# Gated cross-attention followed by a gated top-two mixture of experts

A Trainium2 kernel in raw Bass, and a series of changes to it. Each change is traced through the code, then its result is given.

The kernel runs 32 batches in chunks of four: it normalises `x`, projects and rotates queries and keys, forms softmax attention over 16 heads, adds the gated result to `x_sb`, and then routes rows to two of eight experts. SP moves data and stacks the bf16 parts of queries and keys, PE does matmuls and transposes, the Activation engine does exponentials and copies out of PSUM, DVE does statistics, maxima and residuals, and Pool does powers and low-order parts. Each engine unrolls its own loop over `b`, working some batches ahead or behind, with `c, u = b // CH, b % CH` choosing the per-chunk steps. The eight PSUM banks have named roles, among them `SMALL` (bank 5), `HB` (bank 6) and `PR` (bank 7), which several steps share. Ordering between engines comes from counted semaphores, mostly one count per batch, chunk or group, and DMA loads count 16 each.

## The inputs

The reference program's inputs, by name, type and shape:

~~~text
x: float32 [32, 128, 128]
ctx_1024: float32 [32, 128, 128]
g_xattn: float32 [1]
g_ffn: float32 [1]
L0_xattn_Wq_w: float32 [128, 128]
L0_xattn_Wq_b: float32 [128]
L0_xattn_Wk_w: float32 [128, 128]
L0_xattn_Wk_b: float32 [128]
L0_xattn_Wv_w: float32 [128, 128]
L0_xattn_Wv_b: float32 [128]
L0_xattn_Wo_w: float32 [128, 128]
L0_xattn_Wo_b: float32 [128]
L0_ffn_norm_scale: float32 [128]
L0_ffn_w_router: float32 [8, 128]
L0_ffn_w_up: float32 [8, 704, 128]
L0_ffn_w_down: float32 [8, 128, 352]
~~~

## The kernel

This version passes the check below. Parts that the changes do not touch are left out, as marked.

~~~python
import concourse.bass as bass
import numpy as np
from concourse import mybir
from contextlib import ExitStack
F32 = mybir.dt.float32
BF16 = mybir.dt.bfloat16
U32 = mybir.dt.uint32
I32 = mybir.dt.int32
ALU = mybir.AluOpType
ACT = mybir.ActivationFunctionType
AX = mybir.AxisListType
B, S, D = 32, 128, 128
NH, DK = 16, 8
NI = NH // 2
E, H = 8, 352
CH = 4
NCH = B // CH
CT = CH * S
COMBO_Q = (0, 0, 0, 1, 1, 2)
COMBO_K = (0, 1, 2, 0, 1, 0)
SLOT = 8
NMAX = 2
ROWS = DK * SLOT - NMAX
STACKED = 16 * 2 * len(COMBO_Q)
HC = -(-H // 128)
EW = 2 * H + HC * D
CAP = B * S + 128
TRASH = E * CAP
TILE_BITS = (TRASH // 128).bit_length()
SLOTS = 128 * 2 ** TILE_BITS
YR = 4
R = 8
NT = -(-(2 * B * S + E * 127) // 128)
NT += -NT % R
RW = 132
NCA = 3 * 128
WARM1, WARM2 = 24, 12
PAD_ROW = 2 * B * S
SCORE_SCALE = float(1.0 / np.sqrt(np.float32(DK)))
def counts(value):
    return not isinstance(value, int) or value > 0
def apart(eng, sem):
    eng.sem_inc(sem, 1)
class Chain:
    def __init__(self, eng, sem, base):
        self.eng, self.sem, self.base, self.n = eng, sem, base, 0
    def link(self, ins):
        self.n += 1
        ins.then_inc(self.sem, 1)
        self.eng.wait_ge(self.sem, self.base + self.n)
def flamingo(nc, x, ctx_in, gates, consts, wqk, bqk, wv, bvb, wo, bob, nscale, wr, wup, wdn, tokrow, out):
    ctx = ExitStack()
    with ctx:
        def sb(name, shape, dt=F32):
            return ctx.enter_context(nc.sbuf_tensor(name, shape, dt))
        def sem(name):
            return ctx.enter_context(nc.semaphore(name))
        slots_dram = nc.dram_tensor("slots_dram", [SLOTS, RW], F32, kind="Internal").ap()
        result_dram = nc.dram_tensor("result_dram", [2 * B * S, D], F32, kind="Internal").ap()
# ... lines 60 to 72 left out
        warm = sb("warm", [128, 512], BF16)
        gate_sb = sb("gate_sb", [128, 2])
        ns_sb = sb("ns_sb", [128, 1])
        wr_sb = sb("wr_sb", [128, E])
# ... lines 77 to 132 left out
        bank = [ctx.enter_context(nc.psum_tensor(f"bank{i}", [128, 512], F32)) for i in range(8)]
        SB, STB, PVB, SMALL, HB, PR = bank[0:2], bank[2:4], bank[4], bank[5], bank[6], bank[7]
        PB = PR
        heads_ps = HB[:, :].rearrange("p (h d) -> p h d", h=NH)
        mT_ps = SMALL[0:NH, 256:384]
        NW0, NW1, NW2 = 3, 2, 5
        w_in, w2_in, zeroed, cast = sem("w_in"), sem("w2_in"), sem("zeroed"), sem("cast")
        x_in, ctx_in_ = [sem(f"x_in{n}") for n in range(4)], [sem("ctx_in0"), sem("ctx_in1")]
        c_in, g_in, d_warm = sem("c_in"), sem("g_in"), sem("d_warm")
        pe_cT, pe_q, pe_k, pe_bo, d_bo = map(sem, ("pe_cT", "pe_q", "pe_k", "pe_bo", "d_bo"))
        a_cT, a_hq, a_hk, a_mq, a_mk, a_v = map(sem, ("a_cT", "a_hq", "a_hk", "a_mq", "a_mk", "a_v"))
        d_rq, d_rk, p_lq, p_lk, d_mh = map(sem, ("d_rq", "d_rk", "p_lq", "p_lk", "d_mh"))
        stack_in = [sem("stack_in0"), sem("stack_in1")]
        m_in = [sem("m_in0"), sem("m_in1")]
        scattered = [sem("scattered0"), sem("scattered1")]
        pe_s, pe_st, pe_pv, pe_mT, pe_aT, pe_o = map(sem, ("pe_s", "pe_st", "pe_pv", "pe_mT", "pe_aT", "pe_o"))
        pe_xT, pe_v, pe_nT, pe_r, pe_pos = map(sem, ("pe_xT", "pe_v", "pe_nT", "pe_r", "pe_pos"))
        a_tg, a_xh, a_xT, a_exp, a_aT, a_xn, a_nT, a_e = map(
            sem, ("a_tg", "a_xh", "a_xT", "a_exp", "a_aT", "a_xn", "a_nT", "a_e"))
        d_max, d_mT, d_rc, d_on, d_x1, d_q = map(sem, ("d_max", "d_mT", "d_rc", "d_on", "d_x1", "d_q"))
        d_stat, d_ve, d_rs, d_stat2, d_ve2, d_t2, d_sc2, d_rt, d_top, d_m12, d_slot, d_sl, d_pr = map(
            sem, ("d_stat", "d_ve", "d_rs", "d_stat2", "d_ve2", "d_t2", "d_sc2", "d_rt", "d_top", "d_m12",
                  "d_slot", "d_sl", "d_pr"))
        a_oT, pe_heads, d_bn, d_sc, d_tp, d_fs, d_ntg = map(
            sem, ("a_oT", "pe_heads", "d_bn", "d_sc", "d_tp", "d_fs", "d_ntg"))
        d_mx, d_slf = sem("d_mx"), sem("d_slf")
        p_rs, p_k, p_rs2 = map(sem, ("p_rs", "p_k", "p_rs2"))
        d_mb, d_cg, d_zero, a_base = map(sem, ('d_mb', 'd_cg', 'd_zero', 'a_base'))
        out_sem, d_apart, p_apart, s_apart = map(sem, ("out_sem", "d_apart", "p_apart", "s_apart"))
        wf_in, padded = sem("wf_in"), [sem(f"padded{i}") for i in range(2)]
        pe_cnt, pe_ts, pe_tab, d_nt, d_ts, d_tab, d_tc = map(
            sem, ("pe_cnt", "pe_ts", "pe_tab", "d_nt", "d_ts", "d_tab", "d_tc"))
        tile_in = [sem(f"tile_in{r}") for r in range(R)]
        sent = [sem(f"sent{r}") for r in range(R)]
        f_x, f_up, f_hT, f_y = map(sem, ("f_x", "f_up", "f_hT", "f_y"))
        fa_x, fa_g, fa_y, fd_i, fd_h, fd_hT = map(sem, ("fa_x", "fa_g", "fa_y", "fd_i", "fd_h", "fd_hT"))
        back_in = [sem(f"back_in{r}") for r in range(YR)]
        d_o, d_o1 = sem("d_o"), sem("d_o1")
        d_rows = sem("d_rows")
        def tile_after(q, r, k):
            return q + (r + k) // R, (r + k) % R
        def is_tile(q, r):
            return not isinstance(q, int) or R * q + r < NT
        def there(n):
            return 0 <= n < NCH
        def real(b):
            return 0 <= b < B
        block = ctx.enter_context(nc.Block())
        @block.sync
        def _(sp):
            def load_x(n):
                sp.dma_start(x_sb[:, CH * n:CH * (n + 1), :], x[CH * n:CH * (n + 1), :, :].rearrange("b s d -> s b d"))\
                    .then_inc(x_in[n % 4], 16)
            def load_ctx(n):
                if n >= 2:
                    sp.wait_ge(pe_cT, n - 1)
                sp.dma_start(ctx_sb[:, n % 2, :, :], ctx_in[CH * n:CH * (n + 1), :, :].rearrange("b s d -> s b d"))\
                    .then_inc(ctx_in_[n % 2], 16)
            def stack(n, t, combos):
                for m in combos:
                    sp.dma_start((qs, ks)[t][m:128:SLOT, n % 2, :, :], parts[:, t, (COMBO_Q, COMBO_K)[t][m], :])\
                        .then_inc(stack_in[n % 2], 16)
            def stack_free(n):
                if n >= 2:
                    sp.wait_ge(pe_st, 16 * (n - 1))
            def stack_q_high(n):
                sp.wait_ge(a_hq, n + 1)
                stack(n, 0, (0, 1, 2))
            def stack_q_low(n):
                sp.wait_ge(a_mq, n + 1)
                stack(n, 0, (3, 4))
                sp.wait_ge(p_lq, n + 1)
                stack(n, 0, (5,))
            def stack_k_high(n):
                sp.wait_ge(a_hk, n + 1)
                stack(n, 1, (0, 3, 5))
            def stack_k_low(n):
                sp.wait_ge(a_mk, n + 1)
                stack(n, 1, (1, 4))
                sp.wait_ge(p_lk, n + 1)
                stack(n, 1, (2,))
            def maxima(b):
                sp.wait_ge(d_mT, b + 1)
                t0 = (b % CH) * S
                for part in range(NMAX):
                    row = ROWS + part
                    sp.dma_start(qs[row:128:64, b // CH % 2, :, t0:t0 + S], mTs[:, b % 2, part, :])\
                        .then_inc(m_in[b % 2], 16)
            def store(c):
                sp.wait_ge(d_o, c + 1)
                sp.dma_start(out[CH * c:CH * (c + 1), :, :].rearrange("b s d -> s b d"), x_sb[:, CH * c:CH * (c + 1), :])\
                    .then_inc(out_sem, 16)
# ... lines 225 to 250 left out
            for b in range(B):
# ... lines 252 to 255 left out
                if u == 2 and there(c + 4):
                    load_x(c + 4)
                    load_ctx(c + 4)
                if real(b + 1):
                    maxima(b + 1)
                if u == 0 and there(c + 1):
# ... lines 262 to 294 left out
            def fetch(c):
                if counts(c - YR + 1):
                    sp.wait_ge(d_o, c - YR + 1)
                sp.dma_start(yl[:, c % YR, :, :, :], result_dram[c * 2 * CT:(c + 1) * 2 * CT, :]
                             .rearrange("(b s k) d -> s b k d", s=S, k=2)).then_inc(back_in[c % YR], 16)
# ... lines 300 to 308 left out
        def _(pool):
            def power(n):
                pool.wait_ge(d_ve, n + 1)
                if n:
                    pool.wait_ge(a_xh, n)
                nc.gpsimd.tensor_tensor(rs[:, :], ve[:, :], mhalf[:, 0, :], ALU.pow).then_inc(p_rs, 1)
# ... lines 315 to 323 left out
            def low(n, t):
                pool.wait_ge((a_mq, a_mk)[t], n + 1)
                nc.gpsimd.tensor_tensor(parts[:, t, 2, :], r1[:, t, :], parts[:, t, 1, :], ALU.subtract)\
                    .then_inc((p_lq, p_lk)[t], 1)
            def power2(c):
                pool.wait_ge(d_ve2, c + 1)
                nc.gpsimd.tensor_tensor(rs2[:, c % 2, :, :], ve2[:, :, :], mhalf[:, :, :], ALU.pow).then_inc(p_rs2, 1)
# ... lines 331 to 351 left out
            pool.wait_ge(zeroed, 4)
            pool.wait_ge(c_in, 16 * NW0)
            rotate_k(0)
            power(1)
# ... lines 356 to 399 left out
        def _(act):
            def normalise(n):
                act.wait_ge(d_rs, n + 1)
                if n:
                    act.wait_ge(pe_xT, n)
                for k in range(CH):
                    last = nc.scalar.activation(xh[:, k, :], x_sb[:, CH * n + k, :], ACT.Identity,
                                                bias=nmr[:, k:k + 1], scale=rs[:, k:k + 1])
                last.then_inc(a_xh, 1)
            def transposed_x(n, ps):
                act.wait_ge(pe_xT, n + 1)
                if n:
                    act.wait_ge(d_q, n)
                nc.scalar.activation(xTs[:, :], ps[:, :], ACT.Copy).then_inc(a_xT, 1)
            def transposed_ctx(n, ps):
                act.wait_ge(pe_cT, n + 1)
                if n:
                    act.wait_ge(p_k, n)
                    act.wait_ge(pe_v, n)
                nc.scalar.activation(cTs[:, :], ps[:, :], ACT.Copy).then_inc(a_cT, 1)
            def high(n, t, ps):
                if n:
                    act.wait_ge(stack_in[(n - 1) % 2], STACKED * ((n - 1) // 2 + 1))
                act.wait_ge((pe_q, pe_k)[t], n + 1)
                nc.scalar.activation(parts[:, t, 0, :], ps[:, :], ACT.Identity, bias=bqk_sb[:, t:t + 1])\
                    .then_inc((a_hq, a_hk)[t], 1)
            def middle(n, t):
                act.wait_ge((d_rq, d_rk)[t], n + 1)
                nc.scalar.activation(parts[:, t, 1, :], r1[:, t, :], ACT.Copy).then_inc((a_mq, a_mk)[t], 1)
# ... lines 429 to 433 left out
                                     ACT.Copy).then_inc(a_v, 1)
            def exponent(b, g):
                act.wait_ge(pe_st, 4 * b + g + 1)
                if b:
                    act.wait_ge(pe_pv, 4 * (b - 1) + g + 1)
                nc.scalar.activation(pt[:, 4 * g:4 * g + 4, :], STB[g % 2][:, :].rearrange("p (h s) -> p h s", h=4),
                                     ACT.Exp, scale=SCORE_SCALE).then_inc(a_exp, 1)
            def heads_out(b):
                act.wait_ge(pe_pv, 4 * b + 4)
                if b:
                    act.wait_ge(pe_heads, b)
                nc.scalar.activation(oT[:, :, :].rearrange("p g s -> p (g s)"), PVB[:, :], ACT.Copy).then_inc(a_oT, 1)
            def attended(b):
                act.wait_ge(pe_aT, b + 1)
                if b:
                    act.wait_ge(pe_o, b)
                nc.scalar.activation(onT[:, :], SMALL[:, 0:D], ACT.Copy).then_inc(a_aT, 1)
            def rows(c, batches):
                act.wait_ge(d_sc2, c + 1)
                act.wait_ge(scattered[c % 2], 16 + 128 * (c // 2))
                for k in batches:
                    last = nc.scalar.activation(xr[:, c % 2, k, :, 0:D], x_sb[:, CH * c + k:CH * c + k + 1, :].to_broadcast([128, 2, D]),
                                                ACT.Identity, bias=nb2[:, k:k + 1], scale=rs2[:, c % 2, 1, k:k + 1])
                if CH - 1 in batches or c == NCH - 1:
                    last.then_inc(a_xn, 1)
            def rows_transposed(c):
                act.wait_ge(pe_nT, c + 1)
                if c:
                    act.wait_ge(pe_r, c)
                nc.scalar.activation(nTs[:, :], PR[:, :], ACT.Identity, scale=ns_sb[:, 0:1]).then_inc(a_nT, 1)
            def expert_exp(c):
                act.wait_ge(d_top, c + 1)
                nc.scalar.activation(ee[:, :, :], sub[:, :, :], ACT.Exp).then_inc(a_e, 1)
            def stack_k_first(combos):
                for m in combos:
                    act.dma_start(ks[m:128:SLOT, 0, :, :], parts[:, 1, COMBO_K[m], :]).then_inc(stack_in[0], 16)
            act.dma_start(con[:, 0:NCA], consts[:, 0:NCA]).then_inc(c_in, 16)
            act.dma_start(wqk_sb[:, :, :], wqk).then_inc(c_in, 16)
            act.dma_start(bqk_sb[:, :], bqk).then_inc(c_in, 16)
            act.dma_start(gate_sb[:, :], gates).then_inc(g_in, 16)
            normalise(0)
            act.wait_ge(g_in, 16)
            nc.scalar.activation(tg[:, :], gate_sb[:, :], ACT.Tanh).then_inc(a_tg, 1)
            transposed_x(0, HB)
            transposed_ctx(0, PR)
            act.wait_ge(c_in, 16 * NW0)
            high(0, 0, STB[0])
            high(0, 1, STB[1])
            middle(0, 0)
            middle(0, 1)
            act.wait_ge(zeroed, 2)
            act.wait_ge(a_hk, 1)
            stack_k_first((0, 3, 5))
            act.wait_ge(a_mk, 1)
            stack_k_first((1, 4))
            normalise(1)
            act.wait_ge(p_lk, 1)
            stack_k_first((2,))
            act.wait_ge(w2_in, 16 * NW2)
            values(0, SMALL)
            transposed_x(1, HB)
            transposed_ctx(1, PR)
            high(1, 0, HB)
            high(1, 1, PR)
            middle(1, 0)
            for b in range(B + CH + 1):
                c, u = b // CH, b % CH
                if real(b - 1):
                    heads_out(b - 1)
                if real(b):
                    exponent(b, 0)
                    exponent(b, 1)
                if u == 0 and there(c + 1):
                    middle(c + 1, 1)
                if u == 2 and there(c - 1):
                    rows(c - 1, (0, 1))
                if u == 3 and there(c - 1):
                    rows_transposed(c - 1)
                if real(b):
                    exponent(b, 2)
                if u == 0 and there(c + 1):
                    values(c + 1, PR)
                if u == 1 and there(c + 2):
                    transposed_x(c + 2, PR)
                if u == 2 and there(c + 2):
                    high(c + 2, 0, PR)
                if real(b - 1):
                    attended(b - 1)
                if u == 2 and there(c - 1) and c < NCH:
                    rows(c - 1, (2, 3))
                if u == 0 and there(c - 2):
                    expert_exp(c - 2)
                if real(b):
                    exponent(b, 3)
                if u == 0 and there(c + 2):
                    normalise(c + 2)
                if u == 1 and there(c + 2):
                    transposed_ctx(c + 2, PR)
                if u == 3 and there(c + 2):
                    high(c + 2, 1, PR)
                    middle(c + 2, 0)
            nc.scalar.activation(silu_table[:, :], tg[:, 0:1], ACT.Silu)
# ... lines 536 to 540 left out
            def base(b):
                nc.scalar.activation(x_sb[:, bass.ds(b, 1), :], x_sb[:, bass.ds(b, 1), :], ACT.Identity,
                                     bias=fbias[:, bass.ds(b, 1)], scale=fscale[:, bass.ds(b, 1)]).then_inc(a_base, 1)
# ... lines 544 to 581 left out
        def _(dve):
            def statistics(n):
                dve.wait_ge(x_in[n % 4], 16 * (n // 4 + 1))
                for k in range(CH):
                    last = nc.vector.bn_stats(st6[:, k, :], x_sb[:, CH * n + k, :])
                last.then_inc(d_stat, 1)
            def variance(n):
                dve.wait_ge(d_stat, 2 * n + 1)
                for k in range(CH):
                    last = nc.vector.bn_aggr(mv[:, k, :], st6[:, k, :])
                last.then_inc(d_stat, 1)
            def widen(n):
                dve.wait_ge(d_stat, 2 * n + 2)
                nc.vector.tensor_scalar(ve[:, :], mv[:, :, 1], 1e-5, None, ALU.add).then_inc(d_ve, 1)
            def shift(n):
                dve.wait_ge(p_rs, n + 1)
                nc.vector.scalar_tensor_tensor(nmr[:, :], mv[:, :, 0], -1.0, rs[:, :], ALU.mult, ALU.mult)\
                    .then_inc(d_rs, 1)
            def rotate_q(n):
                dve.wait_ge(a_xT, n + 1)
                if n:
                    dve.wait_ge(pe_q, n)
                for dst, tab in ((qa, cosT), (qb, sinT)):
                    last = nc.vector.tensor_tensor(dst[:, :].rearrange("p (k s) -> p k s", k=CH),
                                                   xTs[:, :].rearrange("p (k s) -> p k s", k=CH),
                                                   tab.unsqueeze(1).to_broadcast([128, CH, S]), ALU.mult)
                last.then_inc(d_q, 1)
            def remainder(n, t, ps):
                dve.wait_ge((a_hq, a_hk)[t], n + 1)
                if n:
                    dve.wait_ge((p_lq, p_lk)[t], n)
                nc.vector.scalar_tensor_tensor(r1[:, t, :], ps[:, :], bqk_sb[:, t:t + 1], parts[:, t, 0, :],
                                               ALU.add, ALU.subtract).then_inc((d_rq, d_rk)[t], 1)
# ... lines 615 to 621 left out
            def maximum_high(b):
                dve.wait_ge(pe_mT, b + 1)
                if b >= 2:
                    dve.wait_ge(m_in[b % 2], 32 * (b // 2))
                nc.vector.tensor_copy(mTs[:, b % 2, 0, :], mT_ps).then_inc(d_mh, 1)
            def maximum_low(b):
                dve.wait_ge(d_mh, b + 1)
                nc.vector.tensor_tensor(mTs[:, b % 2, 1, :], mT_ps, mTs[:, b % 2, 0, :], ALU.subtract).then_inc(d_mT, 1)
            def sums(b):
                dve.wait_ge(pe_heads, b + 1)
                nc.vector.reciprocal(rc[:, :], heads_ps[:, :, DK]).then_inc(d_rc, 1)
# ... lines 633 to 638 left out
            def add_attention(b):
                dve.wait_ge(pe_o, b + 1)
                dve.wait_ge(a_xh, b // CH + 1)
                nc.vector.scalar_tensor_tensor(x_sb[:, b, :], SMALL[:, D:2 * D], tg[:, 0:1], x_sb[:, b, :],
                                               ALU.mult, ALU.add).then_inc(d_x1, 1)
            def statistics1(b):
                dve.wait_ge(d_x1, b + 1)
                nc.vector.bn_stats(st6b[:, b % CH, :], x_sb[:, b, :]).then_inc(d_bn, 1)
            def statistics2(c):
# ... lines 648 to 654 left out
            def scales2(c):
                if c:
                    dve.wait_ge(a_xn, c)
                dve.wait_ge(p_rs2, c + 1)
                nc.vector.scalar_tensor_tensor(nb2[:, :], mv2[:, :, 0], -1.0, rs2[:, c % 2, 1, :], ALU.mult, ALU.mult)\
                    .then_inc(d_sc2, 1)
                nc.vector.tensor_scalar(fscale[:, CH * c:CH * c + CH], rs2[:, c % 2, 0, :], tg[:, 1:2], 1.0, ALU.mult, ALU.add)
                nc.vector.scalar_tensor_tensor(fbias[:, CH * c:CH * c + CH], mv2[:, :, 0], ntg[:, 0:1], rs2[:, c % 2, 0, :],
                                               ALU.mult, ALU.mult).then_inc(d_fs, 1)
# ... lines 664 to 670 left out
            def take_scores(c):
                dve.wait_ge(pe_r, c + 1)
                if c:
                    dve.wait_ge(a_e, c)
                nc.vector.tensor_copy(sc[:, :, :], HB[:, 0:CH * E].rearrange("p (k e) -> p k e", k=CH)).then_inc(d_sc, 1)
            def choose_values(c):
                dve.wait_ge(d_sc, c + 1)
                for k in range(CH):
                    last = nc.vector.max(top[:, k, :], sc[:, k, :])
                last.then_inc(d_mx, 1)
# ... lines 681 to 696 left out
            def take_positions(c):
                dve.wait_ge(pe_pos, c + 1)
                nc.vector.tensor_tensor(tp[:, :, :], HB[:, 64:64 + CH * E].rearrange("p (k e) -> p k e", k=CH), ebase4,
                                        ALU.add).then_inc(d_tp, 1)
# ... lines 701 to 707 left out
            def place(c):
                dve.wait_ge(d_sl, c + 1)
                nc.vector.tensor_tensor(carry[:, :], carry[:, :], cs[:, :], ALU.add)
                nc.vector.tensor_reduce(slf[:, :, :], tm[:, :, :, :], AX.X, ALU.add).then_inc(d_slf, 1)
            def place_numbers(c):
                dve.wait_ge(d_slf, c + 1)
                nc.vector.tensor_copy(slu[:, c % 2, :, :], slf[:, :, :].rearrange("p a k -> p k a")).then_inc(d_slot, 1)
            def probabilities(c, step):
                if step == 0:
                    dve.wait_ge(a_e, c + 1)
                    nc.vector.tensor_reduce(sume[:, :], ee[:, :, :], AX.X, ALU.add).then_inc(d_pr, 1)
                if step == 1:
                    dve.wait_ge(d_pr, 2 * c + 1)
                    nc.vector.reciprocal(rsum[:, :], sume[:, :]).then_inc(d_pr, 1)
                if step == 2:
                    dve.wait_ge(d_pr, 2 * c + 2)
                    nc.vector.scalar_tensor_tensor(xr[:, c % 2, :, :, D + 1], ee[:, :, 0:2], tg[:, 1:2],
                                                   rsum[:, :].unsqueeze(2).to_broadcast([128, CH, 2]), ALU.mult, ALU.mult)\
                        .then_inc(d_cg, 1)
# ... lines 727 to 739 left out
            widen(1)
            dve.wait_ge(c_in, 16 * NW0)
            rotate_q(0)
            remainder(0, 0, STB[0])
            remainder(0, 1, STB[1])
            shift(1)
            dve.wait_ge(w_in, 16 * NW1)
# ... lines 747 to 766 left out
            for g in range(4):
                maximum(1, g)
            remainder(1, 0, HB)
            remainder(1, 1, PR)
            for b in range(B + CH + 2):
                c, u = b // CH, b % CH
                if real(b + 2):
                    maximum(b + 2, 0)
                if real(b + 1):
                    maximum_high(b + 1)
                    maximum_low(b + 1)
                if real(b + 2):
                    maximum(b + 2, 1)
                if u == 0 and there(c - 2):
                    choose_values(c - 2)
                if real(b - 1):
                    sums(b - 1)
                if u == 0 and there(c + 2) and c:
                    shift(c + 2)
                if u == 1 and there(c - 2):
                    place_rows(c - 2)
                if real(b - 1):
                    divide(b - 1)
                if u == 0 and there(c - 2):
                    choose_experts(c - 2)
                if u == 1 and there(c - 2):
                    place(c - 2)
                if real(b + 2):
                    maximum(b + 2, 2)
                if u == 0 and there(c - 2):
                    choose_masks(c - 2)
                if u == 1 and there(c - 2):
                    place_numbers(c - 2)
                    probabilities(c - 2, 0)
                if u == 2 and there(c + 3):
                    statistics(c + 3)
                if u == 3 and there(c + 3):
                    variance(c + 3)
                if u == 2 and c == NCH:
                    last_rows()
                if real(b + 2):
                    maximum(b + 2, 3)
                if u == 0 and there(c - 2):
                    choose_sum(c - 2)
                if u == 1 and there(c - 2):
                    probabilities(c - 2, 1)
                if u == 3 and there(c + 3):
                    widen(c + 3)
                if u == 2 and there(c + 2):
                    remainder(c + 2, 0, PR)
                if real(b - 1):
                    add_attention(b - 1)
                if u == 0 and there(c - 2):
                    take_positions(c - 2)
                if u == 3 and there(c - 1):
                    take_scores(c - 1)
                if u == 1 and there(c - 2):
                    probabilities(c - 2, 2)
                if real(b - 1):
                    statistics1(b - 1)
                if u == 0 and there(c - 1):
                    statistics2(c - 1)
                if u == 1 and there(c - 1):
                    scales2(c - 1)
                if u == 1 and there(c + 2):
                    rotate_q(c + 2)
                if u == 3 and there(c + 2):
                    remainder(c + 2, 1, PR)
            ch = Chain(dve, d_tc, 0)
            dve.wait_ge(pe_cnt, 1)
            ch.link(nc.vector.tensor_scalar(cnt_i[:, :], PB[0:E, 0:1], 127.0, None, ALU.add))
            ch.link(nc.vector.tensor_scalar(nt_i[:, :], cnt_i[:, :], 7, None, ALU.arith_shift_right))
            nc.vector.tensor_tensor(padrow[:, :], PB[0:1, 8:8 + E], ebase4[0:1, 0, :], ALU.add)
            nc.vector.tensor_copy(ntf[:, :], nt_i[:, :]).then_inc(d_nt, 1)
            dve.wait_ge(pe_ts, 1)
            ch.link(nc.vector.tensor_copy(tsf[:, :], PB[0:E, 16:17]))
            nc.vector.scalar_tensor_tensor(tc[:, :], tsf[:, :], -1.0, exp_tile, ALU.mult, ALU.add)
            ch.link(nc.vector.tensor_tensor(tef[:, :], tsf[:, :], ntf[:, :], ALU.add))
            ch.link(nc.vector.tensor_scalar(s1[:, :], tile_no, tsf[:, 0:1], None, ALU.is_ge))
            ch.link(nc.vector.scalar_tensor_tensor(sel[:, :], tile_no, tef[:, 0:1], s1[:, :], ALU.is_lt, ALU.mult))
            nc.vector.scalar_tensor_tensor(tabv[:, 0, :], tile_no, tc[:, 0:1], sel[:, :], ALU.add, ALU.mult)
            nc.vector.tensor_scalar(tabv[:, 1, :], sel[:, :], exp_no, None, ALU.mult).then_inc(d_ts, 1)
            dve.wait_ge(pe_tab, 1)
            pairs = PB[0:1, 32:32 + NT].rearrange("p (n two) -> p n two", two=2)
            ch.link(nc.vector.tensor_scalar(odd[:, :], pairs[:, :, 1], float(TRASH // 128), float(2 ** TILE_BITS), ALU.add, ALU.mult))
            nc.vector.scalar_tensor_tensor(rows2[:, :], pairs[:, :, 0], float(TRASH // 128), odd[:, :], ALU.add, ALU.add)
            ch.link(nc.vector.tensor_tensor(shifted[:, 0:NT // 4, :].rearrange("p q r -> p (q r)"), PB[0:1, 32 + NT:32 + 2 * NT],
                                            place8, ALU.mult))
            nc.vector.tensor_reduce(w4[:, :], shifted[:, 0:NT // 4, :], AX.X, ALU.add)
            ch.link(nc.vector.tensor_reduce(w3[:, :], shifted[:, 1:NT // 4 + 1, 0:3], AX.X, ALU.add))
            nc.vector.scalar_tensor_tensor(word[:, :], w3[:, :], float(8 ** 4), w4[:, :], ALU.mult, ALU.add).then_inc(d_tab, 1)
            def result_rows(q, r):
                t = R * q + r
                dve.wait_ge(tile_in[r], 16 * (q + 1))
                if counts(16 * q):
                    dve.wait_ge(sent[r], 16 * q)
                nc.vector.tensor_copy(yi[:, r:r + 1], xs[:, r, D:D + 1].bitcast(U32))
                nc.vector.tensor_copy(yc[:, r:r + 1], xs[:, r, D + 1:D + 2]).then_inc(fd_i, 1)
            def hidden(q, r):
                t = R * q + r
                dve.wait_ge(fa_g, t + 1)
                dve.wait_ge(f_up, 2 * t + 2)
                if counts(t - 1):
                    dve.wait_ge(f_hT, t - 1)
                nc.vector.tensor_tensor(hh[:, r % 2, :], sg[:, r % 2, :], bank[2 * (r % 2) + 1][:, 0:H], ALU.mult)\
                    .then_inc(fd_h, 1)
# ... lines 873 to 906 left out
        def _(pe):
            mm = nc.tensor.matmul
            def keep_warm(ps, n):
                for _ in range(n):
                    mm(ps[:, :], warm[:, 0:128], warm[:, :], start=True, stop=True)
# ... lines 912 to 946 left out
            def scores(b, g):
                c, t0 = b // CH, (b % CH) * S
                if g == 0 and b % CH == 0:
                    pe.wait_ge(stack_in[c % 2], STACKED * (c // 2 + 1))
                if 4 * b + g > 1:
                    pe.wait_ge(d_max, 4 * b + g - 1)
                for k in range(4):
                    i, row = 4 * (g // 2) + k, (g % 2) * 64
                    last = mm(SB[g % 2][:, k * S:(k + 1) * S], qs[row:row + ROWS, c % 2, i, t0:t0 + S],
                              ks[row:row + ROWS, c % 2, i, t0:t0 + S], start=True, stop=True)
                last.then_inc(pe_s, 1)
            def scores_by_key(b, g):
                c, t0 = b // CH, (b % CH) * S
                if g == 0:
                    pe.wait_ge(m_in[b % 2], 32 * (b // 2 + 1))
                if 4 * b + g > 1:
                    pe.wait_ge(a_exp, 4 * b + g - 1)
                for k in range(4):
                    i, row = 4 * (g // 2) + k, (g % 2) * 64
                    last = mm(STB[g % 2][:, k * S:(k + 1) * S], ks[row:row + 64, c % 2, i, t0:t0 + S],
                              qs[row:row + 64, c % 2, i, t0:t0 + S], start=True, stop=True)
                last.then_inc(pe_st, 1)
            def weighted_values(b, g):
                c = b // CH
                if g == 0:
                    pe.wait_ge(a_v, c + 1)
                    if b:
                        pe.wait_ge(a_oT, b)
                pe.wait_ge(a_exp, 4 * b + g + 1)
                for k in range(4):
                    last = mm(PVB[32 * k:32 * k + DK + 1, g * S:(g + 1) * S], v9[:, c % 2, b % CH, 4 * g + k, :],
                              pt[:, 4 * g + k, :], start=True, stop=True)
                last.then_inc(pe_pv, 1)
            def heads_by_query(b):
                pe.wait_ge(a_oT, b + 1)
                if b:
                    pe.wait_ge(d_on, b)
                c, u = b // CH, b % CH
                if u == 3 and there(c - 1):
                    pe.wait_ge(d_sc, c)
                if u == 0 and there(c - 2):
                    pe.wait_ge(d_tp, c - 1)
                if b == 0:
                    pe.wait_ge(d_rq, 2)
                for g in range(NH // 4):
                    last = nc.tensor.transpose(HB[:, g * S:(g + 1) * S], oT[:, g, :], ident)
                last.then_inc(pe_heads, 1)
            def transpose_maximum(b):
                pe.wait_ge(d_max, 4 * b + 4)
                if b >= 3:
                    pe.wait_ge(d_x1, b - 2)
                nc.tensor.transpose(mT_ps, nmx[:, b % 2, :], ident).then_inc(pe_mT, 1)
            def transpose_attended(b):
                pe.wait_ge(d_on, b + 1)
                pe.wait_ge(d_mT, min(b + 3, B))
                nc.tensor.transpose(SMALL[:, 0:D], on[:, :], ident).then_inc(pe_aT, 1)
            def project_out(b):
                pe.wait_ge(a_aT, b + 1)
                mm(SMALL[:, D:2 * D], ones[0:1, :], bop[:, :], start=True, stop=False)
                mm(SMALL[:, D:2 * D], onT[:, :], wo_sb[:, :], start=False, stop=True).then_inc(pe_o, 1)
            def transpose_rows(c):
                pe.wait_ge(a_xn, c + 1)
                pe.wait_ge(d_rq, min(c + 4, NCH))
                pe.wait_ge(d_rk, min(c + 3, NCH))
                pe.wait_ge(a_v, min(c + 3, NCH))
                for k in range(CH):
                    if c == NCH - 1 and k == CH // 2:
                        pe.wait_ge(d_rows, 1)
                    last = nc.tensor.transpose(PR[:, k * S:(k + 1) * S], xr[:, c % 2, k, 0, 0:D], ident)
                last.then_inc(pe_nT, 1)
            def router(c, b):
                pe.wait_ge(a_nT, c + 1)
                pe.wait_ge(d_on, min(b, B))
                for k in range(CH):
                    last = mm(HB[:, k * E:(k + 1) * E], nTs[:, k * S:(k + 1) * S], wr_sb[:, :], start=True, stop=True)
                last.then_inc(pe_r, 1)
            def positions(c, b):
                pe.wait_ge(d_mb, c + 1)
                pe.wait_ge(d_on, min(b, B))
                for k in range(CH):
                    dst = HB[:, 64 + k * E:64 + (k + 1) * E]
                    mm(dst, upperb, mb[:, k, :], start=True, stop=False)
                    for kk in range(k):
                        mm(dst, onesb, mb[:, kk, :], start=False, stop=False)
                    last = mm(dst, onesb, carry[:, :], start=False, stop=True)
                last.then_inc(pe_pos, 1)
            pe.wait_ge(d_warm, 1)
            keep_warm(SB[0], WARM1)
            pe.wait_ge(c_in, 16 * NW0)
            transposes_x(0, HB)
            transposes_ctx(0, PR)
            project_q(0, STB[0])
            project_k(0, STB[1])
# ... lines 1040 to 1043 left out
            pe.wait_ge(a_cT, 1)
            transposes_ctx(1, PR)
            pe.wait_ge(w2_in, 16 * NW2)
            pe.wait_ge(a_v, 1)
# ... lines 1048 to 1050 left out
            pe.wait_ge(a_cT, 2)
            project_k(1, PR)
            pe.wait_ge(cast, 1)
            pe.wait_ge(d_zero, 5)
# ... lines 1055 to 1059 left out
                scores(1, g)
            pe.wait_ge(d_rq, 1)
            pe.wait_ge(d_rk, 1)
            keep_warm(STB[0], WARM2)
            for b in range(B + CH + 1):
                c, u = b // CH, b % CH
                if real(b):
                    scores_by_key(b, 0)
                    scores_by_key(b, 1)
                if real(b + 2):
                    scores(b + 2, 0)
                if real(b + 1):
                    transpose_maximum(b + 1)
                if real(b - 1):
                    heads_by_query(b - 1)
                if real(b + 2):
                    scores(b + 2, 1)
                if real(b):
                    weighted_values(b, 0)
                    scores_by_key(b, 2)
                if u == 0 and there(c + 1):
                    project_v(c + 1, PR)
                if u == 1 and there(c + 2):
                    transposes_x(c + 2, PR)
                if u == 2 and there(c + 2):
                    project_q(c + 2, PR)
                if u == 3 and there(c + 2):
                    project_k(c + 2, PR)
                if real(b):
                    weighted_values(b, 1)
                    scores_by_key(b, 3)
                if real(b + 2):
                    scores(b + 2, 2)
                if real(b - 1):
                    transpose_attended(b - 1)
                if real(b + 2):
                    scores(b + 2, 3)
                if real(b):
                    weighted_values(b, 2)
                if real(b - 1):
                    project_out(b - 1)
                if u == 0 and there(c - 2):
                    positions(c - 2, b)
                if u == 1 and there(c + 2):
                    transposes_ctx(c + 2, PR)
                if u == 2 and there(c - 1):
                    transpose_rows(c - 1)
                if u == 3 and there(c - 1):
                    router(c - 1, b)
                if real(b):
                    weighted_values(b, 3)
            pe.wait_ge(d_slot, NCH)
            mm(PB[0:E, 0:1], carry[:, :], onesb[:, 0:1], start=True, stop=True)
            mm(PB[0:1, 8:8 + E], onesb[:, 0:1], carry[:, :], start=True, stop=True).then_inc(pe_cnt, 1)
            pe.wait_ge(d_nt, 1)
            mm(PB[0:E, 16:17], upper[0:E, 0:E], ntf[:, :], start=True, stop=True).then_inc(pe_ts, 1)
            pe.wait_ge(d_ts, 1)
            mm(PB[0:1, 32:32 + 2 * NT], ones[0:E, 0:1], tabv[:, :, :].rearrange("p a t -> p (a t)"), start=True, stop=True)\
                .then_inc(pe_tab, 1)
            pe.wait_ge(d_tab, 1)
            pe.wait_ge(wf_in, 16 * (E + HC))
            def experts_from(n):
                w = pe.value_load(word[0:1, bass.ds(n, 1)], min_val=0, max_val=8 ** 7 - 1)
                return [((w >> (3 * r)) & 7) * EW for r in range(7)]
            def transpose_tile(q, r):
                t = R * q + r
                pe.wait_ge(tile_in[r], 16 * (q + 1))
                if counts(t):
                    pe.wait_ge(fa_x, t)
                nc.tensor.transpose(bank[4][:, 0:128], xs[:, r, 0:D], ident).then_inc(f_x, 1)
            def up(q, r, w):
                t = R * q + r
                pe.wait_ge(fa_x, t + 1)
                if counts(t - 1):
                    pe.wait_ge(fd_h, t - 1)
                mm(bank[2 * (r % 2)][:, 0:H], xT[:, r % 2, :], wf_sb[:, bass.ds(w + H, H)], start=True, stop=True)\
                    .then_inc(f_up, 1)
                mm(bank[2 * (r % 2) + 1][:, 0:H], xT[:, r % 2, :], wf_sb[:, bass.ds(w, H)], start=True, stop=True)\
                    .then_inc(f_up, 1)
            def transpose_hidden(q, r):
                t = R * q + r
                pe.wait_ge(fd_h, t + 1)
                if counts(t):
                    pe.wait_ge(fd_hT, t)
                for n in range(HC):
                    w = min(128, H - 128 * n)
                    last = nc.tensor.transpose(bank[5][0:w, 128 * n:128 * n + 128], hh[:, r % 2, 128 * n:128 * n + w], ident)
                last.then_inc(f_hT, 1)
            def down(q, r, w):
# ... lines 1149 to 1181 left out
def lay_out(inp):
# ... lines 1183 to 1185 left out
    def stacked(w):
        return w.reshape(NI, 2, DK, -1).transpose(1, 2, 0, 3).reshape(NH * DK, -1)
# ... lines 1188 to 1197 left out
    con = np.concatenate([
        np.eye(128, dtype=f), cos, sin, (grid[:, None] < grid[None, :]).astype(f), np.ones((128, 128), f),
        np.broadcast_to(np.tile(np.arange(E, dtype=f), CH), (128, CH * E)),
        np.broadcast_to(np.tile(np.arange(E, dtype=f) * f(CAP), CH), (128, CH * E)),
# ... lines 1202 to 1208 left out
    return dict(
        x=a["x"], ctx_in=a["ctx_1024"],
        gates=r(np.concatenate([a["g_xattn"], a["g_ffn"]])[None, :], (128, 2)), consts=con, wqk=wqk, bqk=bqk,
        wv=a["L0_xattn_Wv_w"].T[:, order], bvb=a["L0_xattn_Wv_b"][order][:, None],
        wo=a["L0_xattn_Wo_w"].T[order], bob=a["L0_xattn_Wo_b"][None, :],
# ... lines 1214 to 1217 left out
def kernel(**inputs):
# ... lines 1219 to 1222 left out
    for name, value in lay_out(inputs).items():
        value = np.ascontiguousarray(value)
        arrays[f"in_{name}"] = value
        args[name] = nc.dram_tensor(f"in_{name}", value.shape, mybir.dt.from_np(value.dtype), kind="ExternalInput").ap()
    args["out"] = nc.dram_tensor("out_0", (B, S, D), F32, kind="ExternalOutput").ap()
# ... lines 1228 to 1231 left out
~~~

## The check

Each version is built for the chip and then run in the instruction-level simulator with its race detector on. The run must end, and the outputs must be finite and agree with the reference within bounds. A version can fail by a data race (a PSUM bank conflict among them), a semaphore race, a deadlock, NaN or inf, wrong values, a read of memory that it has not written, or a refusal by the build. The simulator fills memory that was never written with NaN and refuses most reads of bytes that still belong to an earlier tile.

## Change 1, to the kernel above

~~~diff
--- before.py
+++ after.py
@@ -476,7 +476,6 @@
             nc.scalar.activation(tg[:, :], gate_sb[:, :], ACT.Tanh).then_inc(a_tg, 1)
             transposed_x(0, HB)
             transposed_ctx(0, PR)
-            act.wait_ge(c_in, 16 * NW0)
             high(0, 0, STB[0])
             high(0, 1, STB[1])
             middle(0, 0)
~~~

The change removes the Activation queue's wait for `c_in` at `16 * NW0` ahead of `high(0, 0, STB[0])`. Two things are to be checked: whether the wait on `pe_q` or `pe_k` inside `high` implies that the load of `bqk_sb` has landed, and whether every later Activation read of data counted by `c_in` is still ordered after its load.

Three loads count on `c_in`: `con`, `wqk_sb` and `bqk_sb`, 16 each, 48 together, which is `16 * NW0`. A wait for 48 passes only once all three have posted their full counts, and the Trainium skill's DMA page makes the full count the sign that data has landed. PE performs that wait before `transposes_x(0, HB)`, `project_q(0, STB[0])` and `project_k(0, STB[1])`. `high(0, 0, STB[0])` awaits `pe_q` at 1 and `high(0, 1, STB[1])` awaits `pe_k` at 1, for products PE starts behind its own wait. The read of `bqk_sb` is therefore ordered after its load.

Ahead of these, `normalise(0)` reads `x_sb`, `nmr` and `rs` behind `d_rs`, and the Tanh reads `gate_sb` behind `g_in`. `transposed_x(0, HB)` awaits `pe_xT` at 1, which also lies behind PE's wait. Each later call, from `high(1, 0, HB)` to `high(7, 1, PR)`, follows on the same in-order queue. The order holds throughout, and no increment is removed.

Verdict: it passes the check.

Result: the version passed the check.

## Change 2, on top of change 1

~~~diff
--- before.py
+++ after.py
@@ -470,9 +470,9 @@
             act.dma_start(con[:, 0:NCA], consts[:, 0:NCA]).then_inc(c_in, 16)
             act.dma_start(wqk_sb[:, :, :], wqk).then_inc(c_in, 16)
             act.dma_start(bqk_sb[:, :], bqk).then_inc(c_in, 16)
-            act.dma_start(gate_sb[:, :], gates).then_inc(g_in, 16)
+            act.dma_start(gate_sb[:, :], gates).then_inc(c_in, 16)
             normalise(0)
-            act.wait_ge(g_in, 16)
+            act.wait_ge(c_in, 16 * (NW0 + 1))
             nc.scalar.activation(tg[:, :], gate_sb[:, :], ACT.Tanh).then_inc(a_tg, 1)
             transposed_x(0, HB)
             transposed_ctx(0, PR)
~~~

The change makes the load of `gate_sb` count on `c_in` instead of `g_in` and has the Activation queue wait for `16 * (NW0 + 1)` before the Tanh. Two things are to be checked: whether `high(0, 0, STB[0])` reads `bqk_sb` only after its load has landed, and whether PE's wait for `16 * NW0` still guarantees that `con`, `wqk_sb` and `bqk_sb` have all landed.

Four loads now add 16 each to `c_in`: `con`, `wqk_sb`, `bqk_sb` and `gate_sb`, 64 in all. The Activation queue waits for `16 * (NW0 + 1)`, which is 64, before the Tanh, and `high(0, 0, STB[0])` follows on that queue. A count of 64 needs every increment of all four loads. `bqk_sb` has therefore landed before `high` reads it, although the version it starts from has no `c_in` wait directly in front of the call.

PE's `pe.wait_ge(c_in, 16 * NW0)` asks for 48 out of those 64. The four `dma_start` lines stand in a row with no wait between them. The Trainium skill's DMA page states that loads in flight need not complete in issue order and that increments of two sharing a semaphore mix. `wqk_sb`, `bqk_sb` and `gate_sb` can supply 48 while `con` is still arriving. PE then goes on to `transposes_x(0, HB)` without that guarantee. The threshold no longer names one set of loads, which is a semaphore race on `c_in`.

Verdict: it fails with a semaphore race.

Result: the version failed with a semaphore race.

~~~text
SemaphoreRace: PE (I-4324) waits for semaphore $110 c_in >= 48, which can be met by Activation (I-1198) (incremented it to 16), Activation (I-1199) (incremented it to 32), Activation (I-1200) (incremented it to 48) and also by Activation (I-1199) (incremented it to 32), Activation (I-1200) (incremented it to 48), Activation (I-1201) (incremented it to 64): on hardware the wait may pass after either.
~~~

## Change 3, to the kernel above

~~~diff
--- before.py
+++ after.py
@@ -470,9 +470,9 @@
             act.dma_start(con[:, 0:NCA], consts[:, 0:NCA]).then_inc(c_in, 16)
             act.dma_start(wqk_sb[:, :, :], wqk).then_inc(c_in, 16)
             act.dma_start(bqk_sb[:, :], bqk).then_inc(c_in, 16)
-            act.dma_start(gate_sb[:, :], gates).then_inc(g_in, 16)
+            act.dma_start(gate_sb[:, :], gates).then_inc(c_in, 16)
             normalise(0)
-            act.wait_ge(g_in, 16)
+            act.wait_ge(c_in, 16 * (NW0 + 1))
             nc.scalar.activation(tg[:, :], gate_sb[:, :], ACT.Tanh).then_inc(a_tg, 1)
             transposed_x(0, HB)
             transposed_ctx(0, PR)
~~~

The change moves the completion count of the `gate_sb` load from `g_in` to `c_in`, and the Tanh now waits for `c_in` at `16 * (NW0 + 1)`. Two things are to be checked: whether each wait for `16 * NW0` on PE, DVE and Pool still implies that the three constant loads have landed, and whether the Tanh reads `gate_sb` only after its load has landed.

`act.wait_ge(c_in, 16 * NW0)`, `dve.wait_ge(c_in, 16 * NW0)`, and the same waits on PE and Pool ask for 48. Before the change three loads of 16 made exactly 48. Now `gate_sb` adds a fourth 16, so `c_in` ends at 64 and any three loads' worth of increments reaches the threshold. All four `dma_start` lines are issued back to back on the Activation queue. By the Trainium skill's DMA page, completion is not first-in first-out per issuing engine, so `wqk_sb`, `bqk_sb` and `gate_sb` can make 48 while `con` has not landed.

PE goes from this wait into `transposes_x(0, HB)`, DVE into `rotate_q(0)` and Pool into `rotate_k(0)`. For PE the count of 48 has more than one possible set of sources, so it is a semaphore race.

The Tanh waits for `16 * (NW0 + 1)`, the full 64, which requires every load including `gate_sb`. Its read is ordered. The later 48 on the Activation queue stands behind that 64 and is harmless there.

Verdict: it fails with a semaphore race.

Result: the version failed with a semaphore race.

~~~text
SemaphoreRace: PE (I-4325) waits for semaphore $110 c_in >= 48, which can be met by Activation (I-1198) (incremented it to 16), Activation (I-1199) (incremented it to 32), Activation (I-1200) (incremented it to 48) and also by Activation (I-1199) (incremented it to 32), Activation (I-1200) (incremented it to 48), Activation (I-1201) (incremented it to 64): on hardware the wait may pass after either.
~~~
